# A change to a kernel

A Trainium2 kernel in raw Bass. Each change is traced through the code before it is run; then its result is given, and at the end why.

## The inputs

From the reference program:

~~~python
kernel_name = 'mk_gnn_resnorm_d4_gnn_r16_9fa0d0'
~~~

The reference program's inputs, by name, type and shape:

~~~text
x: float32 [6250, 64]
src: int32 [206250]
dst: int32 [206250]
edge_attr_64: float32 [206250, 64]
L0_gnn_W: float32 [64, 64]
L0_gnn_b: float32 [64]
L0_gnn_gamma: float32 [64]
L0_gnn_beta: float32 [64]
L1_gnn_Kv2v: float32 [4, 64, 64]
L1_gnn_Ke2v: float32 [4, 64, 64]
L1_gnn_Vv2v: float32 [4, 64, 64]
L1_gnn_Ve2v: float32 [4, 64, 64]
L1_gnn_Wu: float32 [4, 128, 128]
L1_gnn_bu: float32 [4, 128]
L1_gnn_ln_g: float32 [4, 128]
L1_gnn_ln_b: float32 [4, 128]
L1_gnn_Wm: float32 [4, 128, 64]
L1_gnn_bm: float32 [4, 64]
L1_gnn_mln_g: float32 [4, 64]
L1_gnn_mln_b: float32 [4, 64]
L1_gnn_Wc: float32 [256, 64]
L1_gnn_bc: float32 [64]
L1_gnn_bn_g: float32 [64]
L1_gnn_bn_b: float32 [64]
L2_gnn_W: float32 [64, 64]
L2_gnn_b: float32 [64]
L3_gnn_beta: float32 [1]
~~~

## The kernel

This version passes the check below. Parts that the changes do not touch are left out, as marked.

~~~python
from contextlib import ExitStack
import concourse.bass as bass
from concourse import mybir
F32 = mybir.dt.float32
BF16 = mybir.dt.bfloat16
I32 = mybir.dt.int32
ALU = mybir.AluOpType
ACT = mybir.ActivationFunctionType
AX = mybir.AxisListType.X
DVE = mybir.EngineType.DVE
PE = mybir.EngineType.PE
P = 128
N = 6250
E = 206250
D = 64
H = 4
G = 4
U = 4
T = -(-E // (P * U * G)) * U * G
NG = T // G
NBK = NG // U
NC = -(-N // P)
NP = NC * P
WIN = P
NW = NP + G * WIN
RUN = 256
RUNS = T * P // RUN
EDGES = NC + 1
PART = 10
NB = 7
BC = NC // NB
ROW1 = D + H * D
PAIR = D + 2 * H * D
SUM3 = D + 1
EPS = 1e-5
EPS1 = 128 * EPS
EPS_NORM = 1e-12
NBLK = -(-NP // 512)
TC = [min(P, T - i) for i in range(0, T, P)]
S = 8
R = T // S
SU = 4
KEY = 13
DUP = 256.0
DD = 7
CH_N = 392
GRP = 4 * CH_N
HALF = 2 * GRP
SLOTS = 4
NU = -(-NC // 2)
W_N = 448
WIDE = 2 * W_N
NQ = NP // WIDE
ASLOTS = 4
XB = 4
BIG = 1.0e30
ARENA = 26112
MAGIC = float(0x5F3759DF)
assert NBK % 2 == 1 and NC == NB * BC and EDGES % PART == 0
assert T == S * R and R % SU == 2 and NP == 2 * HALF and NP == NQ * WIDE and N + S <= NP and N < 1 << KEY
def steps(eng, body, n, first, last=0, u=U, spare=0):
    for g in range(first):
        body(g, g // u, g % u, False)
    with eng.Fori(first // u, (n - spare) // u) as k:
        for s in range(u):
            body(u * k + s, k, s, True)
    for g in range(n - spare, n + last):
        body(g, g // u, g % u, False)
def after(eng, semaphore, value):
    if not isinstance(value, int) or value > 0:
        eng.wait_ge(semaphore, value)
def gnn(nc, a, out):
    ctx = ExitStack()
    with ctx:
        def sb(name, shape, dt=F32):
            return ctx.enter_context(nc.sbuf_tensor(name, shape, dt))
        def sem(name):
            return ctx.enter_context(nc.semaphore(name))
        def dram(name, shape, dt=F32):
            return nc.dram_tensor(name, shape, dt, kind="Internal").ap()
# ... lines 81 to 88 left out
        acc = sb("acc", [P, 2, NW])
# ... lines 90 to 117 left out
        mg = sb("mg", [P, H * D])
# ... lines 119 to 143 left out
        def view(words, shape, parts=(0, P), dt=F32):
            at = arena[parts[0]:parts[1], top[0]:top[0] + words]
            top[0] += words
            at = at if dt == F32 else at.bitcast(dt)
            if len(shape) > 1:
                names = "abcde"[:len(shape)]
                at = at.rearrange(f"p ({' '.join(names)}) -> p {' '.join(names)}",
                                  **dict(zip(names, shape)))
            return at
# ... lines 153 to 189 left out
        both = arena[:, 0:NP]
# ... lines 191 to 194 left out
        nh_t = view(NP, [NP])
        shift_b = view(NP // 2, [NP // 2]).bitcast(BF16)
        nh_b = view(NU * P, [NU, P])
        far_w = [arena[:, top[0] + i * WIDE:top[0] + (i + 1) * WIDE].bitcast(BF16).rearrange(
            "p (a n) -> p a n", a=2) for i in range(2)]
        expo = [view(WIDE, [2, W_N]) for _ in range(XB)]
        den_e, den_o = view(WIDE, [WIDE]), view(WIDE, [WIDE])
        nh_two = arena[:, top[0] - 6 * WIDE:top[0] - 6 * WIDE + 2 * NC * D].rearrange("p (c a d) -> p c a d", a=2, d=D)
        top[0] = ARENA - ASLOTS * 2 * WIDE
        assert nh_two.shape[0] == P and 2 * NC * D <= ARENA - ASLOTS * 2 * WIDE - (NP + NP // 2 + NU * P)
        blk_a = [view(2 * WIDE, [2, WIDE]) for _ in range(ASLOTS)]
        top[0] = 2 * G * WIN
        pair = [view(G * PAIR, [G, PAIR]) for _ in range(U)]
# ... lines 208 to 212 left out
        o_sb = [view(G * H * D, [G * H, D]) for _ in range(2)]
# ... lines 214 to 223 left out
        psum = ctx.enter_context(nc.psum_tensor("psum", [P, 8, 512], F32))
# ... lines 225 to 257 left out
            def __init__(self, tag, slots):
                self.blk_in = [sem(f"blk_in{tag}_{i}") for i in range(slots)]
                self.used = sem(f"blk_used{tag}")
                self.sums = sem(f"half_sums{tag}")
                self.taken = sem(f"half_taken{tag}")
# ... lines 263 to 266 left out
        m_peak = sem("m_peak")
        x_in = [sem(f"adj_x_in{i}") for i in range(ASLOTS)]
        x_dots = sem("x_dots")
        x_exp = sem("x_exp")
        x_prob = sem("x_prob")
        x_used = sem("x_used")
        x_even = sem("x_den_even")
        x_odd = sem("x_den_odd")
        x_merged = sem("x_merged")
        x_sums = sem("x_sums")
        x_taken = sem("x_taken")
        idx_ready = sem("idx_ready1")
        dst_ready = sem("dst_ready1")
        kv_in = [sem(f"kv_in{s}") for s in range(U)]
# ... lines 281 to 292 left out
        chain1 = sem("chain1")
# ... lines 294 to 299 left out
        gm_ready = sem("gm_ready")
        o_done = sem("o_done")
        o_taken = sem("o_taken")
        chain2 = sem("chain2")
        sums1 = sem("sums1")
        added1 = sem("added1")
        y_affine = sem("y_affine")
        msg_ready = sem("msg_ready")
        CH = 15
        C2 = 1
        block = ctx.enter_context(nc.Block())
        loads = [
            (dst_t[:, :], a["dst_t"]),
            (base_b, a["dst_t"][0:1, :].to_broadcast([P, T])), (fm, a["x_t"]),
            (src_t[:, :], a["src_t"]),
            (xn, a["x"].rearrange("(p c) d -> p c d", c=NC)),
# ... lines 316 to 322 left out
        ALL_IN = 16 * len(loads)
# ... lines 324 to 334 left out
        def bases(engine, tiles):
            _, regs = nc.values_load_multi_w_load_instructions(
                tiles, engines=(engine,), min_val=0, max_val=N,
                skip_runtime_bounds_check_because="destinations are nodes")
            return regs
        def stream_heads(engine):
            return [bases(engine, dst_t[0:1, j * R:j * R + 1])[0] for j in range(1, S)]
        key_runs = key_lin.rearrange("(j r e) -> r j e", j=S, r=R)
        def strided(t):
            return t.rearrange("p (j r) -> p j r", j=S)
        def sides(u):
            return range(min(2, NC - 2 * u))
        def rows_of(side):
            return slice(side * D, (side + 1) * D)
        def span(q, i):
            return slice(q * WIDE + i * W_N, q * WIDE + (i + 1) * W_N)
        def halves_of(half, i):
            return slice(half * HALF + i * CH_N, half * HALF + (i + 1) * CH_N)
        def group_bases(engine, g):
            first = dst_t[0:1, bass.ds(g * G, U * G)].rearrange("p (u t) -> p u t", t=G)[:, :, 0]
            return bases(engine, first)
        def block_offsets(engine, g):
            _, regs = nc.values_load_multi_w_load_instructions(
                offs[0:1, bass.ds(g * G, U * G)], engines=(engine,), min_val=0, max_val=(G - 1) * WIN,
                skip_runtime_bounds_check_because="every node has an edge, so a tile begins at most a window on")
            return regs
        @block.vector
        def _(dve):
            V = nc.vector
            def link(ins, mark=None):
                vcount[0] += 1
                ins.then_inc(dve_step, 1)
                dve.wait_ge(dve_step, vcount[0])
                if mark:
                    marks[mark] = vcount[0]
            def act_done(name):
                dve.wait_ge(act_step, act_number[name])
            def wide(v):
                return v.unsqueeze(2).to_broadcast([P, NC, D])
            def rows_norm(dst, src, spare, name):
                total, mean = small[:, 0:NC], dn[:, :]
                link(V.tensor_reduce(total, src, AX, ALU.add))
                link(V.tensor_scalar(mean, total, 1.0 / D, None, ALU.mult))
                link(V.tensor_tensor(src, src, wide(mean), ALU.subtract))
                link(V.tensor_tensor(spare, src, src, ALU.mult))
                link(V.tensor_reduce(total, spare, AX, ALU.add))
                link(V.tensor_scalar(total, total, 1.0 / D, EPS, ALU.mult, ALU.add), mark=name)
                act_done(name)
                link(V.reciprocal(mean, total))
                link(V.tensor_tensor(dst, src, wide(mean), ALU.mult), mark=name + "_out")
            def bn_vectors(name, gamma, beta, src):
                sizes = [(i, min(512, N - i)) for i in range(0, N, 512)]
                for j, (i, n) in enumerate(sizes):
                    link(V.bn_stats(bn_out[0:D, j, :], src[:, i:i + n]))
                mean, var = small[0:D, 50:51], small[0:D, 51:52]
                scale, shift_ = small[0:D, 54:55], small[0:D, 56:57]
                link(V.bn_aggr(small[0:D, 50:52], bn_out[0:D, 0:len(sizes), :].rearrange("p a b -> p (a b)")))
                link(V.tensor_scalar(var, var, EPS, None, ALU.add), mark=name)
                act_done(name)
                link(V.reciprocal(small[0:D, 53:54], var))
                link(V.tensor_tensor(scale, small[0:D, 53:54], gamma, ALU.mult))
                link(V.tensor_tensor(small[0:D, 55:56], scale, mean, ALU.mult))
                link(V.tensor_tensor(shift_, beta, small[0:D, 55:56], ALU.subtract), mark=name + "_vec")
                return scale, shift_
            def evict(name, *ops):
                for b in range(NB):
                    dve.wait_ge(pe_batch, pe_number[name, b])
                    for op in ops:
                        link(op(slice(b * BC, (b + 1) * BC), node_ps[b % 2]), mark=f"{name}{b}")
            def spaced(ps, n):
                return ps[:, 0:BC * P].rearrange("p (c d) -> p c d", c=BC)[:, :, 0:n]
            def one_hot(dst, g):
                return V.tensor_tensor(
                    dst, rel[:, bass.ds(g * G, G)].unsqueeze(2).to_broadcast([P, G, WIN]),
                    iota_f[:, :].unsqueeze(1).to_broadcast([P, G, WIN]), ALU.is_equal)
# ... lines 410 to 423 left out
            def count(values, n, c, counts):
                vcount[0] += 1
                V.tensor_scalar(below[c % PART][:, 0:n], values, node_f[:, c:c + 1], 0.0, ALU.is_le, ALU.add,
                                accum_out=counts[:, c:c + 1]).then_inc(dve_step, 1)
# ... lines 428 to 494 left out
            def hot(g, k, s):
                after(dve, hot_kept[s % 2], 16 * (2 * k + s // 2))
                one_hot(hot_out[s % 2], g).then_inc(hot_made, 1)
# ... lines 498 to 526 left out
            def take_halves(d, to):
                for half in range(2):
                    for i in range(8):
                        dve.wait_ge(d.sums, 16 * half + 8 + i + 1)
                        link(V.tensor_copy(to[:, halves_of(half, i)], psum[:, i, 0:CH_N]))
                        dve.sem_inc(d.taken, 1)
            def add_heads(at_, mark):
                for j, head in enumerate(stream_heads(DVE)):
                    own = at_[:, bass.ds(head, 1)]
                    link(V.tensor_tensor(own, own, at_[:, N + 1 + j:N + 2 + j], ALU.add), mark=mark)
            take_halves(dense0, both)
            add_heads(both, "heads0")
            for half in range(2):
                dve.wait_ge(pe_batch, pe_number["fold0", half])
                own = acc[0:D, 0, half * HALF:(half + 1) * HALF].rearrange("p (i n) -> p i n", n=CH_N)
                link(V.tensor_tensor(own, own, psum[0:D, :, 0:CH_N], ALU.add), mark=f"fold0{half}")
# ... lines 543 to 563 left out
            Q = G * H
            def halves(p):
                return p.rearrange("p t (a n) -> p t a n", a=2)
            def product(k, s):
                z = s % 2
                dve.wait_ge(kv_in[s], 64 * (k + 1))
                dve.wait_ge(keys_in[s], 16 * (k + 1))
                dve.wait_ge(q_in[z], 64 * (2 * k + s // 2 + 1))
                V.tensor_tensor(halves(pair[s][:, :, D:PAIR]), halves(pair[s][:, :, D:PAIR]),
                                q[z].unsqueeze(2).to_broadcast([P, G, 2, H * D]), ALU.mult).then_inc(products, 1)
            held = []
            def sweep1(i, k, s, inside):
                now = [inside or 0 <= i - lag < NG for lag in range(5)]
                z, odd = s % 2, (s + 1) % 2
                if now[4] and s == 0:
                    held[:] = group_bases(DVE, i - 4)
                def stats(t):
                    for h in range(H):
                        V.bn_stats(st[:, t * H + h, :], halves(pair[s][:, :, D:PAIR])[:, t, :, h * D:(h + 1) * D]
                                   ).then_inc(stats1, 1)
                def gate_m(h):
                    dve.wait_ge(m_done, H * (i - 1) + h + 1)
                    dve.wait_ge(gated, H * (i - 1) + h + 1)
                    V.scalar_tensor_tensor(gm[odd][:, h, :, :].rearrange("p t n -> p (t n)"),
                                           psum[:, 4 + h % 2, :], cols[:, 0, h:h + 1],
                                           gate[:, h % 2, :], ALU.add, ALU.mult).then_inc(gm_ready, 1)
                def add():
                    dve.wait_ge(sums1, 2 * (i - 3))
                    after(dve, added1, i - 4)
                    own = acc[:, :, bass.ds(held[s], G * WIN)]
                    V.tensor_tensor(own, own, psum[:, 0:2, :], ALU.add).then_inc(added1, 1)
                if now[0]:
                    after(dve, chain1, i * CH)
                    dve.wait_ge(products, i + 1)
                    stats(0)
                    stats(1)
                if now[1]:
                    after(dve, o_done, 2 * (i - 2))
                    gate_m(0)
                if now[0]:
                    stats(2)
                    stats(3)
                if now[1]:
                    gate_m(1)
                if now[4]:
                    dve.wait_ge(y_affine, 2 * (i - 3))
                    after(dve, sums1, 2 * (i - 5))
                    V.scalar_tensor_tensor(msg[z], y[z], 0.01, y[z], ALU.mult, ALU.max).then_inc(msg_ready, 1)
                n = [0]
                def small_step(ins):
                    ins.then_inc(chain1, 1)
                    n[0] += 1
                def settle():
                    dve.wait_ge(chain1, i * CH + n[0])
                if now[0]:
                    dve.wait_ge(stats1, Q * (i + 1))
# ... lines 620 to 650 left out
                assert n[0] == CH
                if now[1]:
                    gate_m(2)
                if inside or i + 1 < NG:
                    product(k + (s + 1) // U, (s + 1) % U)
                if now[3]:
                    V.tensor_tensor(y[odd], o_sb[odd], root[:, Q:2 * Q].unsqueeze(2).to_broadcast([P, Q, D]),
                                    ALU.mult).then_inc(chain2, 1)
                if now[1]:
                    gate_m(3)
                if now[4]:
                    add()
            product(0, 0)
            steps(dve, sweep1, NG, 8, 4, spare=U)
            dve.wait_ge(added1, NG)
            act_done(f"fm{NBLK - 1}")
            dve.wait_ge(xn_in, 16)
            scale, shift_ = bn_vectors("bn1", vecs[:, 4:5], vecs[:, 5:6], fm)
            link(V.tensor_scalar(fm, fm, scale, shift_, ALU.mult, ALU.add))
            link(V.scalar_tensor_tensor(fm, fm, 0.01, fm, ALU.mult, ALU.max), mark="y1_f")
            evict("y1_n", lambda c, ps: V.tensor_tensor(xa[:, c, :], spaced(ps, D), xn[:, c, :], ALU.add))
            link(V.tensor_tensor(xa, xa, xn, ALU.add))
# ... lines 673 to 707 left out
            for n in range(NU * NQ):
# ... lines 709 to 713 left out
                V.tensor_tensor(own, own, psum[:, 4 * b:4 * b + 4, 0:W_N].rearrange("p (i a) n -> p a i n", a=2)[:, 0:z],
                                ALU.max).then_inc(m_peak, 1)
            dve.wait_ge(m_peak, NU * NQ)
            link(V.tensor_tensor(peak, peak, acc[:, 1, 0:NP], ALU.max))
            for j, head in enumerate(heads):
# ... lines 719 to 734 left out
            def prob(n):
                m, i = n // 2, n % 2
                z = len(sides(m % NU))
                if i == 0:
                    dve.wait_ge(x_in[m % ASLOTS], 16 * (m // ASLOTS + 1))
                dve.wait_ge(x_exp, n + 1)
                own = expo[n % XB][:, 0:z, :]
                V.scalar_tensor_tensor(own, own, BIG, blk_a[m % ASLOTS][:, 0:z, i * W_N:(i + 1) * W_N],
                                       ALU.min, ALU.mult).then_inc(x_prob, 1)
            def sum_odd(n):
                m, i = n // 2, n % 2
                u, w = m % NU, m // NU
                if 2 * u + 1 == NC:
                    dve.wait_ge(x_odd, n)
                    dve.sem_inc(x_odd, 1)
                else:
                    dve.wait_ge(x_prob, n + 1)
                    own, new = den_o[:, i * W_N:(i + 1) * W_N], expo[n % XB][:, 1, :]
                    if u == 0:
                        after(dve, x_merged, w)
                        V.tensor_copy(own, new).then_inc(x_odd, 1)
                    else:
                        dve.wait_ge(x_odd, n - 1)
                        V.tensor_tensor(own, own, new, ALU.add).then_inc(x_odd, 1)
                if u == NU - 1 and i == 1:
                    dve.wait_ge(x_odd, n + 1)
                    dve.wait_ge(x_even, n + 1)
                    V.tensor_tensor(acc[:, 1, w * WIDE:(w + 1) * WIDE], den_e, den_o, ALU.add).then_inc(x_merged, 1)
            last = 2 * NU * NQ
            for n in range(last):
                prob(n)
                if n >= 1:
                    sum_odd(n - 1)
            sum_odd(last - 1)
            dve.wait_ge(x_taken, NQ)
            dve.wait_ge(x_merged, NQ)
            add_heads(acc[:, 1, 0:NP], "den3")
            add_heads(acc[:, 0, 0:NP], "heads3")
            for b in range(NB):
                dve.wait_ge(pe_batch, pe_number["y3_n", b])
# ... lines 775 to 783 left out
        def _(act):
            A = nc.scalar
            def dve_done(mark):
                act.wait_ge(dve_step, marks[mark])
            def root(mark, v):
                dve_done(mark)
                A.activation(v, v, ACT.Sqrt).then_inc(act_step, 1)
            root("deg", dn[:, :])
            dve_done("dinv")
            A.dma_start(dinv_flat.rearrange("(p c) -> p c", c=NC), dn[:, :]).then_inc(dinv_out, 16)
            act.wait_ge(dinv_out, 16)
            A.dma_start(dinv_cols, dinv_flat.rearrange("(o n) -> o n", o=1).to_broadcast([D, NP])).then_inc(dinv_in, 16)
            dve_done("bm_parts")
            for i in range(3):
# ... lines 798 to 802 left out
            A.dma_start(key_lin[full:T * P].rearrange("(t e) -> t e", e=P), turned[0:TC[-1], T // P, :]).then_inc(lin_out, 16)
            act.wait_ge(lin_out, 32)
            for r in range(2):
                A.dma_start(key_rows[r], key_runs[r:r + 1].to_broadcast([P, S, P])).then_inc(rows_in[r], 16)
            def keys_out(g, k, s, inside):
                z = s % 2
                after(act, keys_kept[z], 16 * (2 * k + s // 2))
                for j in range(2):
                    act.wait_ge(keys0_done, 2 * g + j + 1)
                    A.activation(keys0[z][:, 2 * j * H * D:2 * (j + 1) * H * D], psum[:, 2 + 2 * z + j, :],
                                 ACT.Copy).then_inc(keys0_out, 1)
            steps(act, keys_out, NG, U)
            root("bn0", small[0:D, 51:52])
            dve_done("bn0_vec")
            A.activation(fm, fm, ACT.Relu, bias=small[0:D, 56:57], scale=small[0:D, 54:55]).then_inc(act_step, 1)
            root("ln0", small[:, 0:NC])
            dve_done("sweep1")
            def sweep1(i, k, s, inside):
                now = [inside or 0 <= i - lag < NG for lag in range(3)]
                z, odd = s % 2, (s + 1) % 2
                def norm(g, slot, z, h):
                    after(act, alpha_t, H * g + h - 1)
                    for t in range(G):
                        at_ = pair[slot][:, t, D:PAIR].rearrange("p (a n) -> p a n", a=2)[:, :, h * D:(h + 1) * D]
                        to = normal[h % 2][:, t, :].rearrange("p (a d) -> p a d", a=2)
                        n = t * H + h
                        A.activation(to, at_, ACT.Identity, bias=shift[z][:, n:n + 1],
                                     scale=rstd[z][:, n:n + 1]).then_inc(normed, 1)
                def sigmoid(h):
                    act.wait_ge(alpha_t, H * (i - 1) + h + 1)
                    after(act, gm_ready, H * (i - 1) + h - 1)
                    A.activation(gate[:, h % 2, :], psum[:, 2 + h % 2, :], ACT.Sigmoid,
                                 bias=cols[:, 2, h:h + 1], scale=cols[:, 1, h:h + 1]).then_inc(gated, 1)
                def take_o(j):
                    act.wait_ge(o_done, 2 * (i - 2) + j + 1)
                    pair = slice(2 * j * H, 2 * (j + 1) * H)
                    ps = psum[:, 6, :].rearrange("p (q d) -> p q d", d=D)
                    A.activation(o_sq[z][:, pair, 0:D], ps, ACT.Square, scale=(P / D) ** 0.5)
                    A.activation(o_sb[z][:, pair, :], ps, ACT.Copy).then_inc(o_taken, 1)
                if now[1]:
                    norm(i - 1, (s + 3) % U, odd, 1)
                    sigmoid(0)
                    norm(i - 1, (s + 3) % U, odd, 2)
                if now[0]:
                    act.wait_ge(xt_turned, i + 1)
                    after(act, m_done, H * (i - 3))
                    A.activation(xt[s][0:D].rearrange("p t n -> p (t n)"), psum[0:D, 7, :],
                                 ACT.Copy).then_inc(xt_ready, 1)
                if now[1]:
                    sigmoid(1)
                    norm(i - 1, (s + 3) % U, odd, 3)
                    sigmoid(2)
                if now[2]:
                    after(act, chain2, C2 * (i - 3))
                    take_o(0)
                if now[1]:
                    sigmoid(3)
                if now[0]:
                    act.wait_ge(chain1, CH * (i + 1))
                    norm(i, s, z, 0)
                if now[2]:
                    take_o(1)
            steps(act, sweep1, NG, 4, 2)
            for i in range(NBLK):
                act.wait_ge(pe_batch, pe_number["wc", i])
                n = min(512, NP - 512 * i)
                A.activation(fm[:, 512 * i:512 * i + n], psum[0:D, i % 4, 0:n], ACT.Identity,
                             bias=vecs[:, 3:4]).then_inc(act_step, 1)
            root("bn1", small[0:D, 51:52])
            root("ln1", small[:, 0:NC])
# ... lines 873 to 875 left out
            for n in range(NU * NQ):
                z = len(sides(n // NQ))
                act.wait_ge(m_in[n % ASLOTS], 16 * (n // ASLOTS + 1))
                after(act, m_dots, n - 1)
                A.activation(far_w[n % 2][:, 0:z, :], blk_a[n % ASLOTS][:, 0:z, :], ACT.Relu, bias=one_col[:, 0:1],
                             scale=-1.0).then_inc(m_far, 1)
            def take(w):
                act.wait_ge(x_sums, 4 * (w + 1))
                A.activation(acc[:, 0, w * WIDE:(w + 1) * WIDE].rearrange("p (i n) -> p i n", i=2), psum[:, 6:8, 0:W_N],
                             ACT.Copy).then_inc(x_taken, 1)
            act.wait_ge(shift_in, 32)
            for n in range(2 * NU * NQ):
                z, b = len(sides(n // 2 % NU)), n % 3
                act.wait_ge(x_dots, n + 1)
                after(act, x_used, n - XB + 1)
                after(act, x_even, n - XB + 1)
                after(act, x_odd, n - XB + 1)
                A.activation(expo[n % XB][:, 0:z, :], psum[:, 2 * b:2 * b + z, 0:W_N], ACT.Exp).then_inc(x_exp, 1)
                if n % (2 * NU) == 1 and n > 2 * NU:
                    take(n // (2 * NU) - 1)
            take(NQ - 1)
            root("ln3", small[:, 0:NC])
        @block.tensor
        def _(pe):
            M = nc.tensor
            def dve_done(mark):
                pe.wait_ge(dve_step, marks[mark])
            def node_pass(name, op):
                for b in range(NB):
                    if b >= 2:
                        dve_done(f"{name}{b - 2}")
                    for j in range(BC):
                        last = op(b * BC + j, node_ps[b % 2], j)
                    last.then_inc(pe_batch, 1)
            def to_nodes(src, n):
                return lambda c, ps, j: M.transpose(ps[:, j * P:j * P + n], src[0:n, c, :], ident[0:n, 0:n])
            def to_features(src):
                return lambda c, ps, j: M.transpose(ps[0:D, j * P:(j + 1) * P], src[:, c, :], ident[:, :])
            def times(w, n):
                return lambda c, ps, j: M.matmul(ps[:, j * n:(j + 1) * n], fm_c[:, c, :], w, start=True, stop=True)
# ... lines 916 to 933 left out
            def keys(g, k, s, inside):
                z = s % 2
                pe.wait_ge(edge0_in[z], 16 * (2 * k + s // 2 + 1))
                for j in range(2):
                    after(pe, keys0_out, 2 * (g - 2) + j + 1)
                    for t in range(2):
                        last = M.matmul(psum[:, 2 + 2 * z + j, t * H * D:(t + 1) * H * D],
                                        edge0[z][:, 2 * j + t, :], ke[D:P, :], start=True, stop=True)
                    last.then_inc(keys0_done, 1)
# ... lines 943 to 983 left out
            def sweep1(i, k, s, inside):
# ... lines 985 to 989 left out
                def turn_x():
                    pe.wait_ge(kv_in[s], 64 * (k + 1))
                    after(pe, xt_ready, i)
                    pe.sem_inc(turn_go, 1)
                    for t in range(G):
                        last = M.transpose(psum[0:D, 7, t * P:(t + 1) * P], pair[s][:, t, 0:D], ident[:, :])
                    last.then_inc(xt_turned, 1)
                def turn(h):
                    pe.wait_ge(normed, G * (H * (i - 1) + h + 1))
                    after(pe, gated, H * (i - 1) + h - 1)
                    for t in range(G):
                        last = M.transpose(psum[:, 2 + h % 2, t * P:(t + 1) * P],
                                           normal[h % 2][:, t, :], ident[:, :])
                    last.then_inc(alpha_t, 1)
                def m_u(h):
                    pe.wait_ge(xt_ready, i)
                    pe.wait_ge(ea_in[prev], 16 * ((i - 1) // U + 1) if isinstance(i, int) else 16 * (k + (s + 3) // U))
                    after(pe, gm_ready, H * (i - 1) + h - 1)
                    M.matmul(psum[:, 4 + h % 2, :], wvu[:, h, :], xt[prev].rearrange("p t n -> p (t n)"),
                             start=True, stop=True).then_inc(m_done, 1)
                def o_pair(j):
                    after(pe, o_taken, 2 * (i - 2) + j)
                    M.matmul(psum[:, 6, :], ones3[:, :], bm_parts[:, :], start=True, stop=False)
                    pe.wait_ge(gm_ready, H * (i - 1))
                    for t in range(2):
                        at_ = t * H * D
                        for h in range(H):
                            last = M.matmul(psum[:, 6, at_ + h * D:at_ + (h + 1) * D], gm[z][:, h, 2 * j + t, :],
                                            wm[:, h, :], start=False, stop=t * H + h == 2 * H - 1)
                    last.then_inc(o_done, 1)
                def clear_sums():
                    after(pe, added1, i - 4)
                    for half in range(2):
                        M.matmul(psum[:, half, :], zero_row[0:1, :], zero_row[0:1, 0:1].to_broadcast([1, G * WIN]),
                                 start=True, stop=False)
                def sums(j):
                    pe.wait_ge(hot_in[z], 16 * (2 * (k - 1) + s // 2 + 1))
                    pe.wait_ge(msg_ready, i - 3)
                    for t in (2 * j, 2 * j + 1):
                        for half in range(2):
                            last = M.matmul(psum[:, half, bass.ds(held[G * s + t], WIN)],
                                            msg[z][:, t * H + 2 * half:t * H + 2 * half + 2, :].rearrange("p h d -> p (h d)"),
                                            onehot[z][:, t, :], start=False, stop=t == G - 1)
                    last.then_inc(sums1, 1)
                if now[0]:
                    turn_x()
# ... lines 1036 to 1052 left out
                if now[2]:
                    o_pair(1)
                if now[4]:
                    sums(1)
            held = []
            steps(pe, sweep1, NG, 8, 4)
            pe.wait_ge(added1, NG)
            for i in range(NBLK):
                n = min(512, NP - 512 * i)
                if i >= 4:
                    pe.wait_ge(act_step, act_number[f"fm{i - 4}"])
                for j in range(2):
                    last = M.matmul(psum[0:D, i % 4, 0:n], wc[:, j, :], acc[:, j, 512 * i:512 * i + n],
                                    start=j == 0, stop=j == 1)
# ... lines 1067 to 1076 left out
            def folded(c, ps, j):
                return M.matmul(ps[:, j * P:j * P + D], acc_c[:, c, :], fold[:, :], start=True, stop=True)
            def folded_den(c, ps, j):
                folded(c, ps, j)
                return M.matmul(ps[:, j * P + D:j * P + SUM3], den_c[:, c, :], one_col[:, :], start=True, stop=True)
# ... lines 1082 to 1086 left out
            def dots(u, at_, bank, alone):
                for side in sides(u):
                    last = M.matmul(psum[:, bank + side, 0:W_N], nh_b[rows_of(side), u, :], nh_t[rows_of(side), at_],
                                    start=True, stop=alone)
                return last
# ... lines 1092 to 1112 left out
            def scores(n):
                m, i, b = n // 2, n % 2, n % 3
                u, w = m % NU, m // NU
                after(pe, x_exp, n - 2)
                dots(u, span(w, i), 2 * b, False)
                for side in sides(u):
                    last = M.matmul(psum[:, 2 * b + side, 0:W_N], ones_b[rows_of(side), :], shift_b[rows_of(side), span(w, i)],
                                    start=False, stop=True)
                last.then_inc(x_dots, 1)
# ... lines 1122 to 1149 left out
        def _(pool):
            K = nc.gpsimd
# ... lines 1152 to 1163 left out
            def gather(dst, table, idx, landed):
                pool.sem_inc(gather_go, 1)
                for t in range(G):
                    K.indirect_dma_start(out=dst[:, t, :], out_offset=None, in_=table,
                                         in_offset=bass.IndirectOffsetOnAxis(ap=idx[:, t:t + 1], axis=0)
                                         ).then_inc(landed, 16)
            def next_block(blk, r, landed, copied):
                for s in range(U):
                    after(pool, landed[s], 64 * (blk - 1))
                K.tensor_copy(idx_blk[r][:, :], src_t[:, bass.ds(blk * U * G, U * G)]).then_inc(copied, 1)
            def blocks(body, landed, copied, first=1):
                def pair_of(kk, inside):
                    for r in range(2):
                        blk = 2 * kk + r
                        pool.wait_ge(copied, blk + 1)
                        for s in range(U):
                            if s == U // 2 and (inside or blk + 1 < NBK):
                                next_block(blk + 1, (r + 1) % 2, landed, copied)
                            body(blk * U + s, s, idx_blk[r][:, s * G:(s + 1) * G])
                        if not inside and blk + 1 == NBK:
                            break
                next_block(0, 0, landed, copied)
                for kk in range(first):
                    pair_of(kk, False)
                with pool.Fori(first, NBK // 2) as kk:
                    pair_of(kk, True)
                pair_of(NBK // 2, False)
            def put(r, k, s, inside):
                pool.wait_ge(cells_ready, r + 1)
                for j in range(S):
                    q = j // (S // 2)
                    if j % (S // 2) == 0:
                        after(pool, put_done[q], 16 * (S // 2) * r)
                        pool.sem_inc(put_go, 1)
                    K.indirect_dma_start(out=adj, out_offset=bass.IndirectOffsetOnAxis(ap=put_idx[s][:, j:j + 1], axis=0),
                                         in_=put_val[s][:, j:j + 1], in_offset=None, compute_op=ALU.add
                                         ).then_inc(put_done[q], 16)
                pool.sem_inc(reused, 1)
            pool.wait_ge(filled, 16 * 2 * NC)
            steps(pool, put, R, SU, u=SU, spare=2)
            pool.wait_ge(dve_step, marks["sweep1"])
            def affine(g, z):
                y4 = y[z].rearrange("p (t h) d -> p t (h d)", t=G)
                pool.wait_ge(chain2, C2 * (g + 1))
                K.tensor_tensor(y4, y4, mg[:, :].unsqueeze(1).to_broadcast([P, G, H * D]),
                                ALU.mult).then_inc(y_affine, 1)
                pool.wait_ge(y_affine, 2 * g + 1)
                K.tensor_tensor(y4, y4, mb[:, :].unsqueeze(1).to_broadcast([P, G, H * D]),
                                ALU.add).then_inc(y_affine, 1)
            Q = G * H
            def sweep1(g, s, idx):
                z = s % 2
                after(pool, q_in[z], 64 * (g // 2) if isinstance(g, int) else (g - z) * 32)
                K.tensor_copy(idx_dst[z][:, :], dst_t[:, bass.ds(g * G, G)]).then_inc(dst_ready, 1)
                after(pool, normed, Q * (g - 3))
                after(pool, xt_turned, g - 3)
                gather(pair[s][:, :, 0:ROW1], table1, idx, kv_in[s])
                pool.wait_ge(dst_ready, g + 1)
                after(pool, products, g - 1)
                gather(q[z], table1q, idx_dst[z], q_in[z])
                if not isinstance(g, int) or g >= 5:
                    affine(g - 5, 1 - z)
            blocks(sweep1, kv_in, idx_ready, 2)
            for g in range(NG, NG + 5):
                affine(g - 5, (g - 5) % 2)
            for n in range(2 * NU * NQ):
                m, i = n // 2, n % 2
                u, w = m % NU, m // NU
                pool.wait_ge(x_prob, n + 1)
                own, new = den_e[:, i * W_N:(i + 1) * W_N], expo[n % XB][:, 0, :]
                if u == 0:
                    after(pool, x_merged, w)
                    K.tensor_copy(own, new).then_inc(x_even, 1)
                else:
                    pool.wait_ge(x_even, n - 1)
                    K.tensor_tensor(own, own, new, ALU.add).then_inc(x_even, 1)
        @block.sync
        def _(sp):
            def dve_done(mark):
                sp.wait_ge(dve_step, marks[mark])
            for dst, src in loads:
                sp.dma_start(dst, src).then_inc(s_load, 16)
# ... lines 1246 to 1250 left out
            for c in range(NC):
                for half in range(2):
                    sp.dma_start(adj_rows[:, c, half * HALF:(half + 1) * HALF], zeros).then_inc(filled, 16)
            dve_done("deg")
            def whole_group(kept, g):
                if isinstance(g, int):
                    return kept[g, :, :]
                return kept[bass.ds(g, 1), :, :].rearrange("o p n -> (o p) n")
            def keep(g, k, s, inside):
                z = s % 2
                after(sp, keys0_done, 2 * (g - 1))
                sp.dma_start(edge0[z].rearrange("p t n -> p (t n)"), a["edge_t"][:, bass.ds(g * G * P, G * P)]
                             ).then_inc(edge0_in[z], 16)
                if inside or g >= 1:
                    send(g - 1, 1 - z)
            def send(g, z):
                sp.wait_ge(hot_made, g + 1)
                sp.dma_start(whole_group(kept_hot, g), hot_out[z].rearrange("p t w -> p (t w)")
                             ).then_inc(hot_kept[z], 16)
                sp.wait_ge(keys0_out, 2 * (g + 1))
                sp.dma_start(whole_group(kept_keys, g), keys0[z]).then_inc(keys_kept[z], 16)
            def key_tiles(r, k, s, inside):
                if inside or r >= 2:
                    sp.wait_ge(dedup, DD * (r - 2) + 1)
                    sp.dma_start(key_rows[s % 2], key_runs[bass.ds(r, 1)].to_broadcast([P, S, P])
                                 ).then_inc(rows_in[s % 2], 16)
                keep(2 * r, 2 * k + s // 2, 2 * (s % 2), inside)
                keep(2 * r + 1, 2 * k + s // 2, 2 * (s % 2) + 1, True)
            steps(sp, key_tiles, R, SU, u=SU, spare=2)
            send(NG - 1, 1)
            def pair_rows(u, at_):
                return adj_rows[:, 2 * u:2 * u + len(sides(u)), at_]
            def blocks_in(d):
                for half in range(2):
                    for u in range(NU):
                        for piece in range(2):
                            n = (half * NU + u) * 2 + piece
                            after(sp, d.used, n - SLOTS + 1)
                            at_ = half * HALF + piece * GRP
                            sp.dma_start(blk[n % SLOTS][:, 0:len(sides(u)), :], pair_rows(u, slice(at_, at_ + GRP))
                                         ).then_inc(d.blk_in[n % SLOTS], 16)
            for z in range(2):
                sp.wait_ge(hot_kept[z], 16 * (NG // 2))
                sp.wait_ge(keys_kept[z], 16 * (NG // 2))
            sp.wait_ge(dedup, DD * R)
            for q in range(2):
# ... lines 1297 to 1306 left out
            Q = G * H
            def edges(g, k, s, inside):
                if inside or g >= 6:
                    z = s % 2
# ... lines 1311 to 1313 left out
                if inside or g < NG:
                    after(sp, normed, Q * (g - 3))
                    sp.dma_start(pair[s][:, :, ROW1:PAIR], whole_group(kept_keys, g).rearrange("p (t n) -> p t n", t=G)
                                 ).then_inc(keys_in[s], 16)
                    after(sp, m_done, H * (g - 3))
                    sp.dma_start(xt[s][D:P].rearrange("p t n -> p (t n)"),
                                 a["edge_t"][:, bass.ds(g * G * P, G * P)]).then_inc(ea_in[s], 16)
            steps(sp, edges, NG, 8, 6)
            sp.wait_ge(added1, NG)
            sp.dma_start(xn, table1.rearrange("(p c) d -> p c d", c=NC)[:, :, 0:D]).then_inc(xn_in, 16)
            dve_done("y1_f")
            blocks_in(dense2)
            def block_a(u, q, slot, landed):
                sp.dma_start(blk_a[slot][:, 0:len(sides(u)), :], pair_rows(u, slice(q * WIDE, (q + 1) * WIDE))
                             ).then_inc(landed[slot], 16)
            sp.wait_ge(dense2.used, 4 * NU)
            for n in range(NU * NQ):
                after(sp, m_far, n - ASLOTS + 1)
                block_a(n // NQ, n % NQ, n % ASLOTS, m_in)
            sp.wait_ge(m_far, NU * NQ)
            for m in range(ASLOTS):
                block_a(m % NU, m // NU, m, x_in)
# ... lines 1336 to 1341 left out
            for m in range(ASLOTS, NU * NQ):
                sp.wait_ge(x_prob, 2 * (m - ASLOTS + 1))
                block_a(m % NU, m // NU, m % ASLOTS, x_in)
            dve_done("ln3_out")
# ... lines 1346 to 1350 left out
def kernel(**inputs):
# ... lines 1352 to 1356 left out
    def get(name):
        return np.asarray(inputs[name])
    def c(v):
        return np.ascontiguousarray(v)
# ... lines 1361 to 1383 left out
    aps = {n: nc.dram_tensor("in_" + n, v.shape, mybir.dt.from_np(v.dtype), kind="ExternalInput").ap()
           for n, v in arrays.items()}
    out = nc.dram_tensor("out", (N, D), F32, kind="ExternalOutput").ap()
# ... lines 1387 to 1390 left out
~~~

## The check

Each version is built for the chip and then run in the instruction-level simulator with its race detector on. The run must end, and the outputs must be finite and agree with the reference within bounds. A version can fail by a data race, a semaphore race, a deadlock, NaN or inf, wrong values, a read of memory that it has not written, or a refusal by the build. The simulator fills memory that was never written with NaN and refuses most reads of bytes that still belong to an earlier tile.

## Change 1, to the kernel above

~~~diff
--- before.py
+++ after.py
@@ -9,6 +9,7 @@
 AX = mybir.AxisListType.X
 DVE = mybir.EngineType.DVE
 PE = mybir.EngineType.PE
+ACTE = mybir.EngineType.Activation
 P = 128
 N = 6250
 E = 206250
@@ -198,7 +199,7 @@
         far_w = [arena[:, top[0] + i * WIDE:top[0] + (i + 1) * WIDE].bitcast(BF16).rearrange(
             "p (a n) -> p a n", a=2) for i in range(2)]
         expo = [view(WIDE, [2, W_N]) for _ in range(XB)]
-        den_e, den_o = view(WIDE, [WIDE]), view(WIDE, [WIDE])
+        den = view(2 * WIDE, [2, WIDE])
         nh_two = arena[:, top[0] - 6 * WIDE:top[0] - 6 * WIDE + 2 * NC * D].rearrange("p (c a d) -> p c a d", a=2, d=D)
         top[0] = ARENA - ASLOTS * 2 * WIDE
         assert nh_two.shape[0] == P and 2 * NC * D <= ARENA - ASLOTS * 2 * WIDE - (NP + NP // 2 + NU * P)
@@ -270,8 +271,7 @@
         x_exp = sem("x_exp")
         x_prob = sem("x_prob")
         x_used = sem("x_used")
-        x_even = sem("x_den_even")
-        x_odd = sem("x_den_odd")
+        x_den = sem("x_den")
         x_merged = sem("x_merged")
         x_sums = sem("x_sums")
         x_taken = sem("x_taken")
@@ -303,10 +303,11 @@
         chain2 = sem("chain2")
         sums1 = sem("sums1")
         added1 = sem("added1")
+        carried = sem("carried")
         y_affine = sem("y_affine")
         msg_ready = sem("msg_ready")
         CH = 15
-        C2 = 1
+        C2 = G * H
         block = ctx.enter_context(nc.Block())
         loads = [
             (dst_t[:, :], a["dst_t"]),
@@ -587,11 +588,12 @@
                     V.scalar_tensor_tensor(gm[odd][:, h, :, :].rearrange("p t n -> p (t n)"),
                                            psum[:, 4 + h % 2, :], cols[:, 0, h:h + 1],
                                            gate[:, h % 2, :], ALU.add, ALU.mult).then_inc(gm_ready, 1)
-                def add():
+                def carry():
                     dve.wait_ge(sums1, 2 * (i - 3))
                     after(dve, added1, i - 4)
-                    own = acc[:, :, bass.ds(held[s], G * WIN)]
-                    V.tensor_tensor(own, own, psum[:, 0:2, :], ALU.add).then_inc(added1, 1)
+                    after(dve, carried, i - 4)
+                    own = acc[:, :, bass.ds(held[s], 1)]
+                    V.tensor_tensor(own, own, psum[:, 0:2, 0:1], ALU.add).then_inc(carried, 1)
                 if now[0]:
                     after(dve, chain1, i * CH)
                     dve.wait_ge(products, i + 1)
@@ -606,7 +608,7 @@
                 if now[1]:
                     gate_m(1)
                 if now[4]:
-                    dve.wait_ge(y_affine, 2 * (i - 3))
+                    dve.wait_ge(y_affine, i - 3)
                     after(dve, sums1, 2 * (i - 5))
                     V.scalar_tensor_tensor(msg[z], y[z], 0.01, y[z], ALU.mult, ALU.max).then_inc(msg_ready, 1)
                 n = [0]
@@ -654,15 +656,18 @@
                 if inside or i + 1 < NG:
                     product(k + (s + 1) // U, (s + 1) % U)
                 if now[3]:
-                    V.tensor_tensor(y[odd], o_sb[odd], root[:, Q:2 * Q].unsqueeze(2).to_broadcast([P, Q, D]),
-                                    ALU.mult).then_inc(chain2, 1)
+                    for n in range(Q):
+                        h = n % H
+                        V.scalar_tensor_tensor(y[odd][:, n, :], o_sb[odd][:, n, :], root[:, Q + n:Q + n + 1],
+                                               mg[:, h * D:(h + 1) * D], ALU.mult, ALU.mult).then_inc(chain2, 1)
                 if now[1]:
                     gate_m(3)
                 if now[4]:
-                    add()
+                    carry()
             product(0, 0)
             steps(dve, sweep1, NG, 8, 4, spare=U)
             dve.wait_ge(added1, NG)
+            dve.wait_ge(carried, NG)
             act_done(f"fm{NBLK - 1}")
             dve.wait_ge(xn_in, 16)
             scale, shift_ = bn_vectors("bn1", vecs[:, 4:5], vecs[:, 5:6], fm)
@@ -741,31 +746,28 @@
                 own = expo[n % XB][:, 0:z, :]
                 V.scalar_tensor_tensor(own, own, BIG, blk_a[m % ASLOTS][:, 0:z, i * W_N:(i + 1) * W_N],
                                        ALU.min, ALU.mult).then_inc(x_prob, 1)
-            def sum_odd(n):
+            def add_weights(n):
                 m, i = n // 2, n % 2
                 u, w = m % NU, m // NU
-                if 2 * u + 1 == NC:
-                    dve.wait_ge(x_odd, n)
-                    dve.sem_inc(x_odd, 1)
+                z = len(sides(u))
+                dve.wait_ge(x_prob, n + 1)
+                own, new = den[:, 0:z, i * W_N:(i + 1) * W_N], expo[n % XB][:, 0:z, :]
+                if u == 0:
+                    after(dve, x_merged, w)
+                    V.tensor_copy(own, new).then_inc(x_den, 1)
                 else:
-                    dve.wait_ge(x_prob, n + 1)
-                    own, new = den_o[:, i * W_N:(i + 1) * W_N], expo[n % XB][:, 1, :]
-                    if u == 0:
-                        after(dve, x_merged, w)
-                        V.tensor_copy(own, new).then_inc(x_odd, 1)
-                    else:
-                        dve.wait_ge(x_odd, n - 1)
-                        V.tensor_tensor(own, own, new, ALU.add).then_inc(x_odd, 1)
+                    dve.wait_ge(x_den, n - 1)
+                    V.tensor_tensor(own, own, new, ALU.add).then_inc(x_den, 1)
                 if u == NU - 1 and i == 1:
-                    dve.wait_ge(x_odd, n + 1)
-                    dve.wait_ge(x_even, n + 1)
-                    V.tensor_tensor(acc[:, 1, w * WIDE:(w + 1) * WIDE], den_e, den_o, ALU.add).then_inc(x_merged, 1)
+                    dve.wait_ge(x_den, n + 1)
+                    V.tensor_tensor(acc[:, 1, w * WIDE:(w + 1) * WIDE], den[:, 0, :], den[:, 1, :], ALU.add
+                                    ).then_inc(x_merged, 1)
             last = 2 * NU * NQ
             for n in range(last):
                 prob(n)
                 if n >= 1:
-                    sum_odd(n - 1)
-            sum_odd(last - 1)
+                    add_weights(n - 1)
+            add_weights(last - 1)
             dve.wait_ge(x_taken, NQ)
             dve.wait_ge(x_merged, NQ)
             add_heads(acc[:, 1, 0:NP], "den3")
@@ -818,8 +820,10 @@
             root("ln0", small[:, 0:NC])
             dve_done("sweep1")
             def sweep1(i, k, s, inside):
-                now = [inside or 0 <= i - lag < NG for lag in range(3)]
+                now = [inside or 0 <= i - lag < NG for lag in range(5)]
                 z, odd = s % 2, (s + 1) % 2
+                if now[4] and s == 0:
+                    held[:] = group_bases(ACTE, i - 4)
                 def norm(g, slot, z, h):
                     after(act, alpha_t, H * g + h - 1)
                     for t in range(G):
@@ -862,7 +866,13 @@
                     norm(i, s, z, 0)
                 if now[2]:
                     take_o(1)
-            steps(act, sweep1, NG, 4, 2)
+                if now[4]:
+                    act.wait_ge(sums1, 2 * (i - 3))
+                    after(act, added1, i - 4)
+                    A.activation(acc[:, :, 1:NW][:, :, bass.ds(held[s], G * WIN - 1)], psum[:, 0:2, 1:G * WIN],
+                                 ACT.Copy).then_inc(added1, 1)
+            held = []
+            steps(act, sweep1, NG, 8, 4)
             for i in range(NBLK):
                 act.wait_ge(pe_batch, pe_number["wc", i])
                 n = min(512, NP - 512 * i)
@@ -888,8 +898,7 @@
                 z, b = len(sides(n // 2 % NU)), n % 3
                 act.wait_ge(x_dots, n + 1)
                 after(act, x_used, n - XB + 1)
-                after(act, x_even, n - XB + 1)
-                after(act, x_odd, n - XB + 1)
+                after(act, x_den, n - XB + 1)
                 A.activation(expo[n % XB][:, 0:z, :], psum[:, 2 * b:2 * b + z, 0:W_N], ACT.Exp).then_inc(x_exp, 1)
                 if n % (2 * NU) == 1 and n > 2 * NU:
                     take(n // (2 * NU) - 1)
@@ -1019,6 +1028,7 @@
                     last.then_inc(o_done, 1)
                 def clear_sums():
                     after(pe, added1, i - 4)
+                    after(pe, carried, i - 4)
                     for half in range(2):
                         M.matmul(psum[:, half, :], zero_row[0:1, :], zero_row[0:1, 0:1].to_broadcast([1, G * WIN]),
                                  start=True, stop=False)
@@ -1057,6 +1067,7 @@
             held = []
             steps(pe, sweep1, NG, 8, 4)
             pe.wait_ge(added1, NG)
+            pe.wait_ge(carried, NG)
             for i in range(NBLK):
                 n = min(512, NP - 512 * i)
                 if i >= 4:
@@ -1205,9 +1216,6 @@
             def affine(g, z):
                 y4 = y[z].rearrange("p (t h) d -> p t (h d)", t=G)
                 pool.wait_ge(chain2, C2 * (g + 1))
-                K.tensor_tensor(y4, y4, mg[:, :].unsqueeze(1).to_broadcast([P, G, H * D]),
-                                ALU.mult).then_inc(y_affine, 1)
-                pool.wait_ge(y_affine, 2 * g + 1)
                 K.tensor_tensor(y4, y4, mb[:, :].unsqueeze(1).to_broadcast([P, G, H * D]),
                                 ALU.add).then_inc(y_affine, 1)
             Q = G * H
@@ -1226,17 +1234,6 @@
             blocks(sweep1, kv_in, idx_ready, 2)
             for g in range(NG, NG + 5):
                 affine(g - 5, (g - 5) % 2)
-            for n in range(2 * NU * NQ):
-                m, i = n // 2, n % 2
-                u, w = m % NU, m // NU
-                pool.wait_ge(x_prob, n + 1)
-                own, new = den_e[:, i * W_N:(i + 1) * W_N], expo[n % XB][:, 0, :]
-                if u == 0:
-                    after(pool, x_merged, w)
-                    K.tensor_copy(own, new).then_inc(x_even, 1)
-                else:
-                    pool.wait_ge(x_even, n - 1)
-                    K.tensor_tensor(own, own, new, ALU.add).then_inc(x_even, 1)
         @block.sync
         def _(sp):
             def dve_done(mark):
@@ -1320,6 +1317,7 @@
                                  a["edge_t"][:, bass.ds(g * G * P, G * P)]).then_inc(ea_in[s], 16)
             steps(sp, edges, NG, 8, 6)
             sp.wait_ge(added1, NG)
+            sp.wait_ge(carried, NG)
             sp.dma_start(xn, table1.rearrange("(p c) d -> p c d", c=NC)[:, :, 0:D]).then_inc(xn_in, 16)
             dve_done("y1_f")
             blocks_in(dense2)
~~~

### Trace

1. The hunks in order.
- `ACTE` names the Activation engine.
- `den_e, den_o` become one `den` of [2, WIDE] at the same arena place, with the same 1792 words.
- `x_even` and `x_odd` become `x_den`. `carried` is new. `C2` goes from 1 to 16.
- DVE `add()` becomes `carry()`, which handles column 0 of `psum[:, 0:2]` and of the `acc` window.
- The `y_affine` wait drops from 2 per group to 1.
- The product for `y` becomes 16 instructions that include `mg`. Final waits on `carried` are added.
- `sum_odd` becomes `add_weights`, for both sides.
- ACT sweep1 gets five lags, group bases, a copy of columns 1..511, and `steps(…, 8, 4)`. Its exp wait moves to `x_den`.
- PE `clear_sums` and the PE tail wait on `carried`.
- Pool loses the `mg` multiply and the even-side loop. SP waits on `carried`.

2. Sizes: T = 101·16 = 1616, NG = 404, NC = 49, NU = 25, NP = 6272, NW = 6784, NQ = 7. The largest base is N = 6250. The ACT view starts at column 1, so its last column is 6250 + 1 + 510 = 6761, inside 6784.

3. Does overwriting columns 1..511 lose sums? Edges are walked in tile order, and the windows rely on "a tile begins at most a window on". With destinations in rising order, group g-1 contributes nothing beyond base_g. Only column base_g can already hold a partial sum, and `carry` adds there. If base_g equals base_{g-1}, the add still lands on column 0. If the base moves a full 512, the column keeps its earlier content, as the old add required. The arithmetic holds, given the sorted order that the windows imply.

4. `carry` for g = i-4 reads a column that ACT copy g-1 may have written. `after(dve, added1, i - 4)` demands g copies: 0 at g=0, 1 at g=1, 403 at g=403. `after(dve, carried, i - 4)` orders DVE's own earlier write. Copy g+1 starts at base_{g+1}+1, above column base_g, and it also waits for sums that follow `clear_sums`, which waits on `carried`. The `acc` accesses are therefore ordered or disjoint.

5. ACT trips. Python trips are i=0..7, the Fori runs k=2..100, and the tail is 404..407. At i=4, `held` loads bases 0..3; i=5..7 use slots 1..3. At i=8 it reloads from group 4. At 404 it loads 400..403, the last being i=407. `held = []` exists before `steps` runs. `dst_t` was loaded before the "sweep1" mark by DVE's use of it; the exact lines of the clearing of `acc` are left out.

6. Could ACT's new wait at the end of a trip close a cycle? It waits for `sums1 >= 2*(i-3)`. PE reaches `sums(1)` after `o_pair(1)`, which needs `take_o(0)`, earlier on ACT. DVE's msg for i-4 comes before its `carry`. Norm 0 needs chain1, whose steps come before `gate_m(2)`. PE trip i+1 needs `added1 >= i-3`, which ACT trip i gives. No printed cycle appears.

7. The `y` chain: 16 instructions per group raise `chain2` to 16(g+1), which Pool waits for before its one add. `y_affine >= i-3` equals g+1. `take_o` waits 16(i-3), covering group i-4, the previous owner of the `o_sb` slot. The product order (n = t·H+h, `mg` slice h) matches `p t (h d)`. Each `[P,1]` scalar and both tensors are SBUF operands of legal shape. `mg` is a kernel load that Pool already used behind the "sweep1" mark; its own load wait is left out.

8. PSUM access. DVE reads `psum[:, 0:2, 0:1]` after `dve.wait_ge(sums1, 2 * (i - 3))`. ACT reads `psum[:, 0:2, 1:G * WIN]` after `act.wait_ge(sums1, 2 * (i - 3))`. At i=4 both waits open at the same value, 2. `added1` and `carried` are compared with 0, so `after` drops them. At i=5 each engine wants sums1=4 and added1=1, and DVE also wants carried=1. Does any of these order carry g against copy g? ACT never waits on `carried`, and DVE waits only for copy g-1. Nothing does.

9. The bytes differ: columns 0 and 1..511. Both engines nevertheless read banks 0 and 1 on all four quadrants. The Trainium skill's page "PSUM — Partial Sum Buffer" states that two engines on one bank × quadrant at once collide, ScalarE read with VectorE read included, even at disjoint columns, and that the reads mostly return wrong data. The ACT read is 1022 elements per partition long, and both engines sit at the end of the same trip behind the same increment, so overlap is likely. This is a bank conflict with no closing line.

10. PE is closed off on both sides: `clear_sums` waits for `added1` and `carried` at i-4, so group g's matmuls never meet a read of g-1. The conflict lies only between the two readers.

11. The x phase. `add_weights(0)` and `(1)` copy, then n=2 waits `x_den >= 1`, the same half's previous add. u=24 has z=1, touches only side 0 and still increments. At n=49 the merge waits `x_den >= 50`; n=50 waits `x_merged >= 1`. ACT exp n waits `x_den >= n-3`, so add n-4 has read the slot. DVE's prob(n) waits `x_exp >= n+1`, so through exp n it too comes after add n-4, which DVE issued earlier. The last is n=349. Both sides of `den` are written at u=0 (z=2). The part `weigh` is left out; its `x_used` wait is kept.

12. Tail: DVE, PE and SP wait for both `added1` and `carried` at 404 before reading `acc` or reusing its neighbours. These close.

13. Ranking: the only open place is the pair of reads of PSUM banks 0 and 1 by DVE and ACT, first met at i=4. Values, counts and the phase order otherwise hold. The doubt is whether the race detector counts two reads as a conflict; the physical rule does. The forecast is a bank conflict, with a pass as the near alternative if only overlapping bytes are judged.

Verdict before the run: it fails with a data race (chance of passing: 47 in 100).

### Result

The version failed with a data race.

~~~text
PsumBankConflict: PSUM bank conflict (core 0): DVE READ(psum) and the earlier Activation READ(psum) both use PSUM bank 0, partitions 0-31, and nothing orders them: the earlier instruction is Activation instruction #926 and engine DVE is only synchronized with Activation instructions through #919.
Prior Instruction I-6552 : ACT Activation out=[dt.float32@acc_set:R[Activation_tmp_6550][[13568, 128], [6784, 2], [1, 511]]] in=[dt.float32@psum_set+1:[[4096, 128], [512, 2], [1, 511]], 0, 1, 0] func=ActivationFunctionType.Copy  update:S[added1]++1
Current Instruction I-1613 : DVE TensorTensor out=[dt.float32@acc_set:R[DVE_tmp_1616][[13568, 128], [6784, 2]]] in=[dt.float32@acc_set:R[DVE_tmp_1616][[13568, 128], [6784, 2]], dt.float32@psum_set:[[4096, 128], [512, 2]]] op=AluOpType.add  update:S[carried]++1
~~~

## Trying a fix

Steps 8 and 9 found this: `carry` (DVE, `psum_set`, I-1613) and the `[1, 511]` copy (Activation #926, I-6552) both read bank 0. DVE is synchronized only through #919, since `after(dve, added1, i - 4)` stops at the previous group's copy. `carry` must also wait for its own group's copy.

~~~diff
--- before.py
+++ after.py
@@ -591,5 +591,5 @@
                 def carry():
                     dve.wait_ge(sums1, 2 * (i - 3))
-                    after(dve, added1, i - 4)
+                    dve.wait_ge(added1, i - 3)
                     after(dve, carried, i - 4)
                     own = acc[:, :, bass.ds(held[s], 1)]
~~~

At trip i, copy i-4 raises `added1` to i-3, so `carry` reads banks 0 and 1 only afterwards; the next clear still waits for both. The copy never waits for `carry` of its own group, and its earlier needs on DVE, such as `gate_m` and `chain1`, precede `carry`, so no cycle is visible. The risk lies in PE lines left out and in faults later than i=4: overwritten sums or the reworked `den` phase. Chance of passing: 84 in 100.

The patched version passed the check.

The run confirms that making `carry` wait for its own group's copy removes the reported conflict, and that no cycle or later fault shows in the simulator; the patched version was not run on a chip. The explanation of #919 given with the patch needs a correction: #919 is not the previous group's copy, and at i=4 `after(dve, added1, i - 4)` gives no wait at all. Going back seven Activation instructions from the copy, over the two before it of `take_o(1)` and the four of `norm(i, s, z, 0)`, one reaches `sigmoid(3)` of the same trip, whose increment of `gated` DVE awaits in `gate_m(3)`. The `added1` wait falls short of the group's own copy all the same. The patch cures the fault and keeps the split. It gives up the overlap of DVE's column-0 read with that group's ACT copy. A wait for `carried` at `i - 3` before the copy would be another place.

## Why change 1 failed

The deciding rule is the bank × quadrant rule of the Trainium skill's page "PSUM — Partial Sum Buffer": a ScalarE read and a VectorE read of one bank and quadrant at the same time collide even at disjoint columns, raise an error and mostly return wrong data. Before the change, DVE's `add()` was this sweep's reader of these sums, so no second reader needed ordering. A run on a chip would be harmed whenever the two reads overlap.

The trace in hindsight. The forecast was right, and by the reported cause. Step 8 decided it by showing that the waits reach only group g-1, and step 9 supplied the bank rule. The result settles step 13's doubt, "whether the race detector counts two reads as a conflict": it does. The pass of the patched version, which keeps the overwriting copy, the `y` product with `mg` and the joined `den` phase, agrees with steps 3, 7 and 11 in the simulator, and with step 6 in that no wait closed a cycle. Steps 5 and 7 leaned partly on left-out lines for the clearing of `acc` and the load of `mg`, and step 11 on the left-out `weigh`.

To carry over. When the evacuation of one PSUM bank is split between ScalarE and VectorE, check that a wait orders the two accesses, also within the same group, by bank × quadrant; disjoint columns and two reads give no protection.
